# A change to a kernel

A Trainium2 kernel in raw Bass. Each change is traced through the code before it is run; then its result is given, and at the end why.

## The kernel

This version passes the check below. Parts that the changes do not touch are left out, as marked.

~~~python
from contextlib import ExitStack
import concourse.bass as bass
from concourse import mybir
ALU = mybir.AluOpType
ACT = mybir.ActivationFunctionType
AX = mybir.AxisListType
F32 = mybir.dt.float32
F32R = mybir.dt.float32r
BF16 = mybir.dt.bfloat16
U32 = mybir.dt.uint32
P = 128
STAGES = 5
class Tile:
    def __init__(self, i, offset):
        self.i, self.offset = i, offset
        self.parity = offset % 2
        self.n = 2 * i + offset
        self.fixed = isinstance(i, int)
    def has_before(self, back):
        return self.offset >= back
    def count(self, per=1, k=None, back=0):
        return per * (self.n - back) + (per if k is None else k)
    def turns(self, per, back=0):
        return per * (self.i + (self.offset - back) // 2 + 1)
def pipeline(engine, tiles, step):
    def fixed(k):
        return [Tile(0, k - s) if 0 <= k - s < tiles else None for s in range(STAGES)]
    first = STAGES - 1
    full = tiles - first
    assert full % 2 == 0 and first % 2 == 0
    for k in range(first):
        step(fixed(k))
    with engine.Fori(0, full // 2) as i:
        for odd in range(2):
            step([Tile(i, first + odd - s) for s in range(STAGES)])
    for k in range(tiles, tiles + first):
        step(fixed(k))
def audio_tower(nc, x, taps, wq, bq, wk, bk, wv, bv, gamma, beta, wr, br, w1, b1, w2, b2, out, w_dram):
    BATCH, TIME, C = x.shape
    T = TIME // 2
    E, _, H = w1.shape
    J = 4
    TILES = BATCH // J
    N = J * T
    PAIRS = E // 2
    DK = wq.shape[1]
    SCALE = float(DK) ** -0.5
    EPS = 1e-5
    MASKED = -1e32
    LOWEST = -3.0e38
    EARLY = 6
    assert T == P and 2 * C == P and H == P and N == 512 and DK == C and E == 8
    with ExitStack() as ctx:
        ctx.enter_context(nc.allow_non_contiguous_dma(reason="biases of a few KiB, loaded once"))
        def sb(name, shape, dt=F32):
            return ctx.enter_context(nc.sbuf_tensor(name, shape, dt))
        def bank(name):
            return ctx.enter_context(nc.psum_tensor(name, [P, 512], F32))
        def sem(name):
            return ctx.enter_context(nc.semaphore(name))
# ... lines 61 to 66 left out
        taps_sb = sb("taps_sb", [P, 3])
# ... lines 68 to 74 left out
        gamma_sb = sb("gamma_sb", [P, 1])
        beta_sb = sb("beta_sb", [P, 1])
        beta_row = sb("beta_row", [C, P])
        wr_sb = sb("wr_sb", [P, E])
        wr_g = sb("wr_g", [P, E])
        wr_hl = sb("wr_hl", [P, 2, E], F32R)
        br_sb = sb("br_sb", [P, E])
        br_f = sb("br_f", [P, E])
        w1_sb = sb("w1_sb", [P, E, H])
        w1_g = sb("w1_g", [P, E, H])
        w1_hi = sb("w1_hi", [P, E, H], F32R)
        w1_lo = sb("w1_lo", [P, E, H], F32R)
        b1_sb = sb("b1_sb", [P, E])
        b1_f = sb("b1_f", [P, E])
        w2_sb = sb("w2_sb", [P, E, C])
        b2_sb = sb("b2_sb", [P, PAIRS])
        x_sb = sb("x_sb", [P, BATCH, 3, C])
        y_sb = [sb(f"y_sb{i}", [P, 4, J, C]) for i in range(2)]
        z_sb = sb("z_sb", [P, 2, J, C])
        h_sb = [sb(f"h_sb{i}", [P, J, C]) for i in range(2)]
        hb_sb = [sb(f"hb_sb{i}", [P, J, C]) for i in range(2)]
        h2_all = sb("h2_all", [P, BATCH, C])
        stats1 = sb("stats1", [P, J, 6])
        mom1 = sb("mom1", [P, J, 2])
# ... lines 99 to 101 left out
        xh1 = sb("xh1", [P, J, C])
        split1 = sb("split1", [P, J, 2, C])
# ... lines 104 to 141 left out
        small = bank("small")
        hidden = [bank(f"hidden{i}") for i in range(2)]
        expert = [bank(f"expert{i}") for i in range(2)]
        taps_in = sem("taps_in")
        attn_in = sem("attn_in")
        ffn_in = sem("ffn_in")
        x_ends = sem("x_ends")
        x_in = [sem(f"x_in{i}") for i in range(4)]
        edges = sem("edges")
        consts = sem("consts")
        folded = sem("folded")
        attn_w_ready = sem("attn_w_ready")
        ffn_w_ready = sem("ffn_w_ready")
        w_step = sem("w_step")
        y_ready = sem("y_ready")
        y_shifted = [sem(f"y_shifted{i}") for i in range(2)]
        z_ready = sem("z_ready")
        blur_step = sem("blur_step")
        h_ready = sem("h_ready")
        hb_ready = sem("hb_ready")
        stats1_ready = sem("stats1_ready")
        mom1_ready = sem("mom1_ready")
        ve1_ready = sem("ve1_ready")
        rstd1_ready = sem("rstd1_ready")
        centred1_ready = sem("centred1_ready")
        xh1_ready = sem("xh1_ready")
        hi1_ready = sem("hi1_ready")
        split1_ready = sem("split1_ready")
        x1_turned = sem("x1_turned")
# ... lines 171 to 212 left out
        X_GROUPS = ((0, 1), (1, 2), (2, 4), (4, TILES))
        ATTN_LOADS = 9
        FFN_LOADS = 13
        def tile_of(whole, c):
            return whole[:, bass.ds(J * c.n, J)]
        block = ctx.enter_context(nc.Block())
        @block.sync
        def _(sp):
            rows = x.rearrange("b (t r) c -> t b r c", r=2)
            def load_group(g):
                lo, hi = J * X_GROUPS[g][0], J * X_GROUPS[g][1]
                for a, b in ((0, 112), (112, T - 1)):
                    own = rows[a:b, lo:hi]
                    three = bass.AP(tensor=own.tensor, offset=own.offset, ap=[*own.ap[:2], [1, 3 * C]])
                    sp.dma_start(x_sb[a:b, lo:hi].rearrange("t b r c -> t b (r c)"), three).then_inc(x_in[g], 16)
            load_group(0)
            sp.dma_start(x_sb[T - 1:T, :, 0:2], rows[T - 1:T]).then_inc(x_ends, 16)
            sp.dma_start(x_sb[T - 1:T, :, 2], rows[T - 1:T, :, 1]).then_inc(x_ends, 16)
            for g in range(1, len(X_GROUPS)):
                load_group(g)
            sp.wait_ge(edges, 4)
            def step(stages):
                smooth, project, attend, route, close = stages
                if smooth:
                    c = smooth
                    y = y_sb[c.parity]
                    sp.wait_ge(y_ready, c.count())
                    for a, b in ((0, 112), (112, T - 1)):
                        sp.dma_start(y[a + 1:b + 1, 0], y[a:b, 2]).then_inc(y_shifted[c.parity], 16)
                        sp.dma_start(y[a:b, 3], y[a + 1:b + 1, 1]).then_inc(y_shifted[c.parity], 16)
                if route:
                    c = route
                    sp.wait_ge(w_t_ready, c.count())
                    sp.dma_start(w_dram[c.parity].rearrange("(a t) -> a t", t=T), w_t[:]).then_inc(w_spilled[c.parity], 16)
                    sp.wait_ge(w_spilled[c.parity], c.turns(16))
                    for half in range(2):
                        sp.dma_start(
                            w_bc[c.parity][half * C:(half + 1) * C],
                            w_dram[c.parity].rearrange("(p h t) -> h p t", h=2, t=N)[half].unsqueeze(0).to_broadcast([C, PAIRS, N]),
                        ).then_inc(w_spread[c.parity], 16)
                if close:
                    c = close
                    sp.wait_ge(o_ready, c.count())
                    sp.dma_start(
                        out.rearrange("(n j) t c -> n t j c", j=J)[bass.ds(c.n, 1), :, :, :].rearrange("n t j c -> (n t) j c")
                        if not c.fixed else out[c.n * J:(c.n + 1) * J].rearrange("j t c -> t j c"),
                        tile_of(h2_all, c)).then_inc(stored, 16)
            pipeline(sp, TILES, step)
            sp.wait_ge(stored, 16 * TILES)
        @block.gpsimd
        def _(pool):
            nc.gpsimd.memset(minus_half[:], -0.5)
            for m in (ident, ident16, mask16, two_ident):
                nc.gpsimd.memset(m[:], 0.0).then_inc(consts, 1)
            pool.wait_ge(consts, 4)
            for m in (ident, ident16):
                nc.gpsimd.affine_select(out=m[:], in_=m[:], compare_op=ALU.not_equal, fill=1.0, base=0,
                                        pattern=[[-1, P]], channel_multiplier=1).then_inc(consts, 1)
            nc.gpsimd.affine_select(out=mask16[:], in_=mask16[:], compare_op=ALU.is_ge, fill=MASKED, base=0,
                                    pattern=[[0, J], [-1, T]], channel_multiplier=1).then_inc(consts, 1)
            nc.gpsimd.affine_select(out=two_ident[:], in_=two_ident[:], compare_op=ALU.not_equal, fill=1.0,
                                    base=0, pattern=[[-1, C]], channel_multiplier=1).then_inc(consts, 1)
            pool.wait_ge(consts, 8)
            nc.gpsimd.affine_select(out=two_ident[:], in_=two_ident[:], compare_op=ALU.not_equal, fill=1.0,
                                    base=-C, pattern=[[-1, C]], channel_multiplier=1).then_inc(consts, 1)
            pool.wait_ge(taps_in, 16)
            def centre(c, mom, mom_ready, h, centred, centred_ready, ve, ve_ready, rstd, rstd_ready, xh_ready):
                pool.wait_ge(ve_ready, c.count())
                if c.has_before(1):
                    pool.wait_ge(xh_ready, c.count(back=1))
                nc.gpsimd.tensor_tensor(rstd[:], ve[:], minus_half[:], ALU.pow).then_inc(rstd_ready, 1)
                pool.wait_ge(mom_ready, c.count())
                nc.gpsimd.tensor_tensor(centred[:], h, mom[:, :, 0:1].to_broadcast([P, J, C]),
                                        ALU.subtract).then_inc(centred_ready, 1)
            def step(stages):
                smooth, project, attend, route, close = stages
                if project:
                    c = project
                    pool.wait_ge(h_ready, c.count())
                    if not c.has_before(1):
                        pool.wait_ge(attn_in, 16 * ATTN_LOADS)
                    if c.has_before(2):
                        pool.wait_ge(h2_ready, c.count(back=2))
                    nc.gpsimd.tensor_tensor(hb_sb[c.parity][:], h_sb[c.parity][:],
                                            bv_sb[:].unsqueeze(1).to_broadcast([P, J, C]), ALU.add).then_inc(hb_ready, 1)
                if close:
                    c = close
                    pool.wait_ge(yw_ready, c.count(PAIRS, 2))
                    nc.gpsimd.tensor_tensor(y01[:], yw[0][:], yw[1][:], ALU.add).then_inc(sum_step, 1)
                if smooth:
                    pool.wait_ge(y_shifted[smooth.parity], smooth.turns(64))
                    if smooth.has_before(1):
                        pool.wait_ge(h_ready, smooth.count(back=1))
                if close:
                    c = close
                    pool.wait_ge(yw_ready, c.count(PAIRS, 3))
                    pool.wait_ge(sum_step, c.count(3, 1))
                    nc.gpsimd.tensor_tensor(y012[:], y01[:], yw[2][:], ALU.add).then_inc(sum_step, 1)
                if smooth:
                    c = smooth
                    nc.gpsimd.tensor_scalar(z_sb[:], y_sb[c.parity][:, 0:2], taps_sb[:, 0:1], None,
                                            ALU.mult).then_inc(z_ready, 1)
                if close:
                    c = close
                    pool.wait_ge(yw_ready, c.count(PAIRS, 4))
                    pool.wait_ge(sum_step, c.count(3, 2))
                    nc.gpsimd.tensor_tensor(y_sum[:], y012[:], yw[3][:], ALU.add).then_inc(sum_step, 1)
                if attend:
                    centre(attend, mom2, mom2_ready, tile_of(h2_all, attend), centred2, centred2_ready, ve2, ve2_ready, rstd2,
                           rstd2_ready, xh2_ready)
                if smooth:
                    centre(smooth, mom1, mom1_ready, h_sb[smooth.parity][:], centred1, centred1_ready, ve1, ve1_ready, rstd1,
                           rstd1_ready, xh1_ready)
            pipeline(pool, TILES, step)
        @block.scalar
        def _(act):
            act.dma_start(taps_sb[:], taps.unsqueeze(0).to_broadcast([P, 3])).then_inc(taps_in, 16)
            halves = (slice(0, C), slice(C, P))
            for half in halves:
                act.dma_start(wqk[half, 0:DK], wq).then_inc(attn_in, 16)
                act.dma_start(wqk[half, DK:2 * DK], wk).then_inc(attn_in, 16)
                act.dma_start(wv_sb[half], wv).then_inc(attn_in, 16)
            act.dma_start(bqk[0:DK], bq.unsqueeze(1)).then_inc(attn_in, 16)
            act.dma_start(bqk[DK:P], bk.unsqueeze(1)).then_inc(attn_in, 16)
            act.dma_start(bv_sb[:], bv.unsqueeze(0).to_broadcast([P, C])).then_inc(attn_in, 16)
            for half in halves:
                act.dma_start(w1_sb[half], w1.rearrange("e c h -> c e h")).then_inc(ffn_in, 16)
                act.dma_start(gamma_sb[half], gamma.unsqueeze(1)).then_inc(ffn_in, 16)
                act.dma_start(beta_sb[half], beta.unsqueeze(1)).then_inc(ffn_in, 16)
                act.dma_start(wr_sb[half], wr).then_inc(ffn_in, 16)
            act.dma_start(br_sb[:], br.unsqueeze(0).to_broadcast([P, E])).then_inc(ffn_in, 16)
            act.dma_start(b1_sb[:], b1.rearrange("e h -> h e")).then_inc(ffn_in, 16)
            act.dma_start(w2_sb[:], w2.rearrange("e h c -> h e c")).then_inc(ffn_in, 16)
            for i, half in enumerate(halves):
                act.dma_start(b2_sb[half], b2.rearrange("(p h) c -> h c p", h=2)[i]).then_inc(ffn_in, 16)
            def gelu(c, e):
                act.wait_ge(hidden_done, c.count(E, e + 1))
                if not c.has_before(1) and e == 0:
                    act.wait_ge(ffn_w_ready, 1)
                if c.has_before(1):
                    act.wait_ge(expert_done, c.count(PAIRS, e // 2 + 1, back=1))
                nc.scalar.activation(g_sb[e][:], hidden[e % 2][:], ACT.Gelu, bias=b1_f[:, e:e + 1]).then_inc(g_ready, 1)
            def step(stages):
                smooth, project, attend, route, close = stages
                if route:
                    c = route
                    act.wait_ge(x2_turned, c.count())
                    nc.scalar.activation(x2t[c.parity][:], turned[:], ACT.Copy).then_inc(x2t_ready, 1)
                if close:
                    for e in range(EARLY, E):
                        gelu(close, e)
                if project:
                    c = project
                    act.wait_ge(x1_turned, c.count())
                    if c.has_before(1):
                        act.wait_ge(v_done, c.count(back=1))
                    nc.scalar.activation(x1t[:], turned[:], ACT.Copy).then_inc(x1t_ready, 1)
                if attend:
                    c = attend
                    act.wait_ge(top_ready, c.count())
                    if c.has_before(1):
                        act.wait_ge(probs_turned, c.count(back=1))
                    for j in range(J):
                        nc.scalar.activation(probs[:, j], mixed[:, j * T:(j + 1) * T], ACT.Exp,
                                             bias=top[c.parity][:, j:j + 1]).then_inc(probs_ready, 1)
                if route:
                    c = route
                    act.wait_ge(gap_ready, c.count())
                    nc.scalar.activation(tanh_gap[:], gap[:], ACT.Tanh, scale=0.5).then_inc(tanh_ready, 1)
                if attend:
                    c = attend
                    act.wait_ge(probs_turned, c.count())
                    if c.has_before(1):
                        act.wait_ge(attn_done, c.count(back=1))
                    nc.scalar.activation(probs_t[:].rearrange("p j t -> p (j t)"), turned[:], ACT.Copy).then_inc(probs_t_ready, 1)
                if project:
                    c = project
                    act.wait_ge(qk_done, c.count())
                    if c.has_before(1):
                        act.wait_ge(scores_done, c.count(back=1))
                    nc.scalar.activation(qt[:], mixed[0:DK], ACT.Identity, bias=bqk[0:DK], scale=SCALE)
                    nc.scalar.activation(kt[:], mixed[DK:P], ACT.Identity, bias=bqk[DK:P]).then_inc(qk_ready, 1)
                    act.wait_ge(v_done, c.count())
                    if c.has_before(1):
                        act.wait_ge(v_ready, c.count(back=1))
                    nc.scalar.activation(v_part[:], values[:].rearrange("p (j s c) -> p j s c", j=J, s=2)[:, :, 0],
                                         ACT.Copy).then_inc(v_part_ready, 1)
                if route:
                    for e in range(EARLY):
                        gelu(route, e)
            pipeline(act, TILES, step)
        @block.vector
        def _(dve):
            V = nc.vector
            for y in y_sb:
                V.memset(y[:, 0], 0.0).then_inc(edges, 1)
                V.memset(y[:, 3], 0.0).then_inc(edges, 1)
            for e in range(E):
                V.memset(iota[:, e:e + 1], float(e))
            for i in range(2):
                V.memset(v_sb[i][:, :, C:C + 1], 1.0)
            def prepare_attention():
                dve.wait_ge(attn_in, 16 * ATTN_LOADS)
                V.tensor_copy(wqk_hi[:], wqk[:])
                V.tensor_copy(wv_hl[:, 0], wv_sb[:]).then_inc(w_step, 1)
                V.tensor_scalar(bqk[0:DK], bqk[0:DK], SCALE, None, ALU.mult)
                dve.wait_ge(w_step, 1)
                V.tensor_tensor(wqk_lo[:], wqk[:], wqk_hi[:].bitcast(F32), ALU.subtract)
                V.tensor_tensor(wv_hl[:, 1], wv_sb[:], wv_hl[:, 0].bitcast(F32), ALU.subtract).then_inc(attn_w_ready, 1)
            def prepare_experts():
                dve.wait_ge(ffn_in, 16 * FFN_LOADS)
                V.tensor_copy(beta_row[:], beta_sb[0:C].to_broadcast([C, P])).then_inc(folded, 1)
                V.tensor_scalar(wr_g[:], wr_sb[:], gamma_sb[:], None, ALU.mult)
                V.tensor_scalar(w1_g[:], w1_sb[:], gamma_sb[:], None, ALU.mult).then_inc(w_step, 1)
                dve.wait_ge(w_step, 2)
                V.tensor_copy(wr_hl[:, 0], wr_g[:])
                V.tensor_copy(w1_hi[:], w1_g[:]).then_inc(w_step, 1)
                dve.wait_ge(w_step, 3)
                V.tensor_tensor(wr_hl[:, 1], wr_g[:], wr_hl[:, 0].bitcast(F32), ALU.subtract)
                V.tensor_tensor(w1_lo[:], w1_g[:], w1_hi[:].bitcast(F32), ALU.subtract)
                dve.wait_ge(folded, 2)
                V.tensor_tensor(b1_f[:], small[:, 0:E], b1_sb[:], ALU.add)
                V.tensor_tensor(br_f[:], small[:, E:2 * E], br_sb[:], ALU.add).then_inc(ffn_w_ready, 1)
            def combine(c, p):
                dve.wait_ge(expert_done, c.count(PAIRS, p + 1))
                if p == 0:
                    dve.wait_ge(w_spread[c.parity], c.turns(32))
                V.scalar_tensor_tensor(out=yw[p][:], in0=expert[p % 2][:], scalar=b2_sb[:, p:p + 1],
                                       in1=w_bc[c.parity][:, p], op0=ALU.add, op1=ALU.mult).then_inc(yw_ready, 1)
            def statistics(h, stats, stats_ready):
                for j in range(J):
                    last = V.bn_stats(stats[:, j], h[:, j])
                last.then_inc(stats_ready, 1)
            def moments(c, stats, stats_ready, mom, mom_ready, centred_ready):
                dve.wait_ge(edges, 4)
                dve.wait_ge(stats_ready, c.count())
                if c.has_before(1):
                    dve.wait_ge(centred_ready, c.count(back=1))
                for j in range(J):
                    last = V.bn_aggr(mom[:, j], stats[:, j])
                last.then_inc(mom_ready, 1)
            def scale(c, centred, centred_ready, rstd, rstd_ready, xh, xh_ready):
                dve.wait_ge(rstd_ready, c.count())
                dve.wait_ge(centred_ready, c.count())
                V.tensor_tensor(xh[:], centred[:], rstd[:].unsqueeze(2).to_broadcast([P, J, C]), ALU.mult).then_inc(xh_ready, 1)
            def split_xh(c, xh, xh_ready, split, hi_ready, split_ready, was_turned):
                dve.wait_ge(xh_ready, c.count())
                if c.has_before(1):
                    dve.wait_ge(was_turned, c.count(back=1))
                V.tensor_copy(split[:, :, 0].bitcast(F32R), xh[:]).then_inc(hi_ready, 1)
                dve.wait_ge(hi_ready, c.count())
                V.tensor_tensor(split[:, :, 1], xh[:], split[:, :, 0], ALU.subtract).then_inc(split_ready, 1)
            def blur(c, k):
                if k == 1:
                    dve.wait_ge(z_ready, c.count())
                else:
                    dve.wait_ge(blur_step, c.count(2, 1))
                V.scalar_tensor_tensor(out=z_sb[:], in0=y_sb[c.parity][:, k:k + 2], scalar=taps_sb[:, k:k + 1],
                                       in1=z_sb[:], op0=ALU.mult, op1=ALU.add).then_inc(blur_step, 1)
            def step(stages):
                smooth, project, attend, route, close = stages
                logits = small[:].rearrange("p (j c) -> p j c", j=J)
                if project:
                    scale(project, centred1, centred1_ready, rstd1, rstd1_ready, xh1, xh1_ready)
                if smooth:
                    c = smooth
                    if not c.has_before(1):
                        dve.wait_ge(x_ends, 32)
                    if c.fixed:
                        for g, (lo, hi) in enumerate(X_GROUPS):
                            if lo <= c.n < hi:
                                dve.wait_ge(x_in[g], 32)
                    else:
                        dve.wait_ge(x_in[-1], 32)
                    if c.has_before(2):
                        dve.wait_ge(h_ready, c.count(back=2))
                    mine = x_sb[:, bass.ds(J * c.n, J)].rearrange("p j r c -> p r j c")
                    V.tensor_tensor(y_sb[c.parity][:, 1:3], mine[:, 0:2], mine[:, 1:3], ALU.max).then_inc(y_ready, 1)
                    if not c.has_before(1):
                        prepare_attention()
                if project:
                    split_xh(project, xh1, xh1_ready, split1, hi1_ready, split1_ready, x1_turned)
                if close:
                    combine(close, 0)
                if route:
                    c = route
                    dve.wait_ge(lg_done, c.count())
                    V.tensor_tensor(lg_part[:], logits[:, :, 0:E], br_f[:].unsqueeze(1).to_broadcast([P, J, E]),
                                    ALU.add).then_inc(lg_step, 1)
                if route:
                    c = route
                    dve.wait_ge(lg_step, c.count(2, 1))
                    V.tensor_tensor(lg[:], logits[:, :, E:2 * E], lg_part[:], ALU.add).then_inc(lg_step, 1)
                    dve.wait_ge(lg_step, c.count(2))
                if close:
                    combine(close, 1)
                if route:
# ... lines 510 to 513 left out
                    dve.wait_ge(route_step, c.count(5, 1))
                    V.tensor_tensor(gap[:], best[:, :, 0], best[:, :, 1], ALU.subtract).then_inc(gap_ready, 1)
                    for j in range(J):
                        last = V.max_index(which[:, j], best[:, j], lg[:, j])
# ... lines 518 to 520 left out
                if route:
# ... lines 522 to 529 left out
                    V.tensor_scalar(share[:, 0], tanh_gap[:], 0.5, 0.5, ALU.mult, ALU.add)
                    V.tensor_scalar(share[:, 1], tanh_gap[:], -0.5, 0.5, ALU.mult, ALU.add).then_inc(route_step, 1)
                if close:
                    combine(close, 3)
                if route:
                    c = route
                    dve.wait_ge(route_step, c.count(5, 4))
                    V.tensor_tensor(hot_w[:], hot[:], share[:].unsqueeze(3).to_broadcast([P, 2, J, E]),
                                    ALU.mult).then_inc(route_step, 1)
                    dve.wait_ge(route_step, c.count(5))
                    if c.has_before(1):
                        dve.wait_ge(w_turned, c.count(back=1))
                    V.tensor_tensor(w_sb[:].rearrange("p e j -> p j e"), hot_w[:, 0], hot_w[:, 1],
                                    ALU.add).then_inc(w_sb_ready, 1)
                if smooth:
                    blur(smooth, 1)
                if project:
                    c = project
                    dve.wait_ge(v_part_ready, c.count())
                    if c.has_before(2):
                        dve.wait_ge(attn_done, c.count(back=2))
                    V.tensor_tensor(v_sb[c.parity][:, :, 0:C], values[:].rearrange("p (j s c) -> p j s c", j=J, s=2)[:, :, 1],
                                    v_part[:], ALU.add).then_inc(v_ready, 1)
                if attend:
                    c = attend
                    dve.wait_ge(attn_done, c.count())
                    V.reciprocal(rsum[:], small[:].rearrange("p (j c) -> p j c", j=J)[:, :, C]).then_inc(rsum_ready, 1)
                if smooth:
                    blur(smooth, 2)
# ... lines 559 to 565 left out
                                                      scalar=rsum[:, j:j + 1], in1=hb_sb[c.parity][:, j],
                                                      op0=ALU.mult, op1=ALU.add)
                    last.then_inc(h2_ready, 1)
                    dve.wait_ge(h2_ready, c.count())
                if smooth:
                    c = smooth
                    dve.wait_ge(blur_step, c.count(2))
                    if c.has_before(2):
                        dve.wait_ge(hb_ready, c.count(back=2))
                    V.tensor_tensor(h_sb[c.parity][:], z_sb[:, 0], z_sb[:, 1], ALU.max).then_inc(h_ready, 1)
                if attend:
                    c = attend
                    statistics(tile_of(h2_all, c), stats2, stats2_ready)
                if route:
                    c = route
                    dve.wait_ge(w_turned, c.count())
                    if c.has_before(1):
                        dve.wait_ge(w_spilled[1 - c.parity], c.turns(16, back=1))
                    V.tensor_copy(w_t[:], values[0:E * J, 0:T]).then_inc(w_t_ready, 1)
                if attend:
                    c = attend
                    moments(c, stats2, stats2_ready, mom2, mom2_ready, centred2_ready)
                if smooth:
                    c = smooth
                    dve.wait_ge(h_ready, c.count())
                    statistics(h_sb[c.parity], stats1, stats1_ready)
                if attend:
                    c = attend
                    dve.wait_ge(mom2_ready, c.count())
                    V.tensor_scalar(ve2[:], mom2[:, :, 1], 1.0 + EPS, EPS * EPS, ALU.mult, ALU.add).then_inc(ve2_ready, 1)
                if smooth:
                    c = smooth
                    moments(c, stats1, stats1_ready, mom1, mom1_ready, centred1_ready)
                    dve.wait_ge(mom1_ready, c.count())
                    if c.has_before(1):
                        dve.wait_ge(rstd1_ready, c.count(back=1))
                    V.tensor_scalar(ve1[:], mom1[:, :, 1], EPS, None, ALU.add).then_inc(ve1_ready, 1)
                    if not c.has_before(1):
                        prepare_experts()
                if project:
                    c = project
                    dve.wait_ge(scores_done, c.count())
                    if c.has_before(2):
                        dve.wait_ge(probs_ready, c.count(J, back=2))
                    V.tensor_reduce(top[c.parity][:], mixed[:].rearrange("p (j t) -> p j t", j=J), AX.X, ALU.max,
                                    negate=True).then_inc(top_ready, 1)
                if close:
                    c = close
                    dve.wait_ge(closed, c.count())
                    V.tensor_tensor(tile_of(h2_all, c), values[:, 0:J * C].rearrange("p (j c) -> p j c", j=J),
                                    tile_of(h2_all, c), ALU.add).then_inc(o_ready, 1)
                if attend:
                    scale(attend, centred2, centred2_ready, rstd2, rstd2_ready, xh2, xh2_ready)
                    split_xh(attend, xh2, xh2_ready, split2, hi2_ready, split2_ready, x2_turned)
            pipeline(dve, TILES, step)
        @block.tensor
        def _(pe):
            MM = nc.tensor.matmul
            def up(c, e):
                if not c.has_before(1) and e == 0:
                    pe.wait_ge(ffn_w_ready, 1)
                pe.wait_ge(x2t_ready, c.count())
                if e >= 2:
                    pe.wait_ge(g_ready, c.count(E, e - 1))
                elif c.has_before(1):
                    pe.wait_ge(g_ready, c.count(E, E - 1 + e, back=1))
                x2 = x2t[c.parity][:]
                MM(hidden[e % 2][:], w1_hi[:, e], x2, start=True, stop=False)
                MM(hidden[e % 2][:], w1_lo[:, e], x2, start=False, stop=True).then_inc(hidden_done, 1)
            def down(c, p):
                pe.wait_ge(g_ready, c.count(E, 2 * p + 2))
                if p >= 2:
                    pe.wait_ge(yw_ready, c.count(PAIRS, p - 1))
                elif c.has_before(1):
                    pe.wait_ge(yw_ready, c.count(PAIRS, PAIRS - 1 + p, back=1))
                for half in range(2):
                    e = 2 * p + half
                    last = MM(expert[p % 2][half * C:(half + 1) * C], w2_sb[:, e], g_sb[e][:], start=True, stop=True)
                last.then_inc(expert_done, 1)
            def turn(blocks, done):
                for j in range(J):
                    last = nc.tensor.transpose(turned[:, j * T:(j + 1) * T], blocks[:, j], ident[:])
                last.then_inc(done, 1)
            def step(stages):
                smooth, project, attend, route, close = stages
                if smooth and not smooth.has_before(1):
                    pe.wait_ge(folded, 1)
                    for e in range(E):
                        MM(small[:, e:e + 1], w1_sb[0:C, e], beta_sb[0:C], start=True, stop=True)
                    MM(small[:, E:2 * E], beta_row[:], wr_sb[0:C], start=True, stop=True).then_inc(folded, 1)
                    pe.wait_ge(consts, 9)
                if route:
# ... lines 658 to 664 left out
                if route:
# ... lines 666 to 668 left out
                    if not c.has_before(1):
                        pe.wait_ge(ffn_w_ready, 1)
                    for j in range(J):
                        last = MM(small[:, j * T:j * T + 2 * E], x2t[c.parity][:, j * T:(j + 1) * T],
                                  wr_hl[:].rearrange("p s e -> p (s e)"), start=True, stop=True)
                    last.then_inc(lg_done, 1)
                if project:
                    c = project
                    pe.wait_ge(split1_ready, c.count())
                    if c.has_before(2):
                        pe.wait_ge(x2t_ready, c.count(back=2))
                    turn(split1[:].rearrange("p j s c -> p j (s c)"), x1_turned)
                if close:
# ... lines 682 to 705 left out
                if project:
                    c = project
                    if c.has_before(1):
                        pe.wait_ge(probs_ready, c.count(J, back=1))
                    MM(mixed[:], wqk_hi[:], x1t[:], start=True, stop=False)
                    MM(mixed[:], wqk_lo[:], x1t[:], start=False, stop=True).then_inc(qk_done, 1)
                if attend:
# ... lines 713 to 715 left out
                    if c.has_before(1):
                        pe.wait_ge(lg_step, c.count(2, back=1))
                    for j in range(J):
                        last = MM(small[:, j * T:j * T + C + 1], probs_t[:, j], v_sb[c.parity][:, j], start=True, stop=True)
# ... lines 720 to 753 left out
_INS = ["x", "L0_tok_blur_kernel", "L0_attn_Wq", "L0_attn_bq", "L0_attn_Wk", "L0_attn_bk", "L0_attn_Wv", "L0_attn_bv",
        "L0_ffn_gamma", "L0_ffn_beta", "L0_ffn_Wr", "L0_ffn_br", "L0_ffn_W1", "L0_ffn_b1", "L0_ffn_W2", "L0_ffn_b2"]
def kernel(**inputs):
# ... lines 757 to 761 left out
    for name in _INS:
        a = np.ascontiguousarray(inputs[name])
        arrays[f"in_{name}"] = a
        args.append(nc.dram_tensor(f"in_{name}", a.shape, mybir.dt.from_np(a.dtype), kind="ExternalInput").ap())
    batch, time, channels = inputs["x"].shape
    out = nc.dram_tensor("out", (batch, time // 2, channels), F32, kind="ExternalOutput").ap()
    w_dram = nc.dram_tensor("w_dram", (2, 8 * 512), F32, kind="Internal").ap()
# ... lines 769 to 771 left out
~~~

## The check

Each version is built for the chip and then run in the instruction-level simulator with its race detector on. The run must end, and the outputs must be finite and agree with the reference within bounds. A version can fail by a data race, a semaphore race, a deadlock, NaN or inf, wrong values, a read of memory that it has not written, or a refusal by the build. The simulator fills memory that was never written with NaN and refuses most reads of bytes that still belong to an earlier tile.

## Change 1, to the kernel above

~~~diff
--- before.py
+++ after.py
@@ -89,7 +89,7 @@
         w2_sb = sb("w2_sb", [P, E, C])
         b2_sb = sb("b2_sb", [P, PAIRS])
         x_sb = sb("x_sb", [P, BATCH, 3, C])
-        y_sb = [sb(f"y_sb{i}", [P, 4, J, C]) for i in range(2)]
+        y_all = sb("y_all", [P, 4, BATCH, C])
         z_sb = sb("z_sb", [P, 2, J, C])
         h_sb = [sb(f"h_sb{i}", [P, J, C]) for i in range(2)]
         hb_sb = [sb(f"hb_sb{i}", [P, J, C]) for i in range(2)]
@@ -154,8 +154,7 @@
         ffn_w_ready = sem("ffn_w_ready")
         w_step = sem("w_step")
         y_ready = sem("y_ready")
-        y_shifted = [sem(f"y_shifted{i}") for i in range(2)]
-        z_ready = sem("z_ready")
+        y_shifted = [sem(f"y_shifted{i}") for i in range(4)]
         blur_step = sem("blur_step")
         h_ready = sem("h_ready")
         hb_ready = sem("hb_ready")
@@ -225,21 +224,23 @@
                     own = rows[a:b, lo:hi]
                     three = bass.AP(tensor=own.tensor, offset=own.offset, ap=[*own.ap[:2], [1, 3 * C]])
                     sp.dma_start(x_sb[a:b, lo:hi].rearrange("t b r c -> t b (r c)"), three).then_inc(x_in[g], 16)
+            def shift_group(g):
+                lo, hi = J * X_GROUPS[g][0], J * X_GROUPS[g][1]
+                sp.wait_ge(y_ready, g + 1)
+                for a, b in ((0, 112), (112, T - 1)):
+                    sp.dma_start(y_all[a + 1:b + 1, 0, lo:hi], y_all[a:b, 2, lo:hi]).then_inc(y_shifted[g], 16)
+                    sp.dma_start(y_all[a:b, 3, lo:hi], y_all[a + 1:b + 1, 1, lo:hi]).then_inc(y_shifted[g], 16)
             load_group(0)
             sp.dma_start(x_sb[T - 1:T, :, 0:2], rows[T - 1:T]).then_inc(x_ends, 16)
             sp.dma_start(x_sb[T - 1:T, :, 2], rows[T - 1:T, :, 1]).then_inc(x_ends, 16)
-            for g in range(1, len(X_GROUPS)):
-                load_group(g)
-            sp.wait_ge(edges, 4)
+            load_group(1)
+            sp.wait_ge(edges, 2)
+            for g in range(len(X_GROUPS)):
+                shift_group(g)
+                if g + 2 < len(X_GROUPS):
+                    load_group(g + 2)
             def step(stages):
                 smooth, project, attend, route, close = stages
-                if smooth:
-                    c = smooth
-                    y = y_sb[c.parity]
-                    sp.wait_ge(y_ready, c.count())
-                    for a, b in ((0, 112), (112, T - 1)):
-                        sp.dma_start(y[a + 1:b + 1, 0], y[a:b, 2]).then_inc(y_shifted[c.parity], 16)
-                        sp.dma_start(y[a:b, 3], y[a + 1:b + 1, 1]).then_inc(y_shifted[c.parity], 16)
                 if route:
                     c = route
                     sp.wait_ge(w_t_ready, c.count())
@@ -261,6 +262,17 @@
             sp.wait_ge(stored, 16 * TILES)
         @block.gpsimd
         def _(pool):
+            halves = (slice(0, C), slice(C, P))
+            for half in halves:
+                pool.dma_start(w1_sb[half], w1.rearrange("e c h -> c e h")).then_inc(ffn_in, 16)
+                pool.dma_start(gamma_sb[half], gamma.unsqueeze(1)).then_inc(ffn_in, 16)
+                pool.dma_start(beta_sb[half], beta.unsqueeze(1)).then_inc(ffn_in, 16)
+                pool.dma_start(wr_sb[half], wr).then_inc(ffn_in, 16)
+            pool.dma_start(br_sb[:], br.unsqueeze(0).to_broadcast([P, E])).then_inc(ffn_in, 16)
+            pool.dma_start(b1_sb[:], b1.rearrange("e h -> h e")).then_inc(ffn_in, 16)
+            pool.dma_start(w2_sb[:], w2.rearrange("e h c -> h e c")).then_inc(ffn_in, 16)
+            for i, half in enumerate(halves):
+                pool.dma_start(b2_sb[half], b2.rearrange("(p h) c -> h c p", h=2)[i]).then_inc(ffn_in, 16)
             nc.gpsimd.memset(minus_half[:], -0.5)
             for m in (ident, ident16, mask16, two_ident):
                 nc.gpsimd.memset(m[:], 0.0).then_inc(consts, 1)
@@ -275,7 +287,6 @@
             pool.wait_ge(consts, 8)
             nc.gpsimd.affine_select(out=two_ident[:], in_=two_ident[:], compare_op=ALU.not_equal, fill=1.0,
                                     base=-C, pattern=[[-1, C]], channel_multiplier=1).then_inc(consts, 1)
-            pool.wait_ge(taps_in, 16)
             def centre(c, mom, mom_ready, h, centred, centred_ready, ve, ve_ready, rstd, rstd_ready, xh_ready):
                 pool.wait_ge(ve_ready, c.count())
                 if c.has_before(1):
@@ -299,21 +310,9 @@
                     c = close
                     pool.wait_ge(yw_ready, c.count(PAIRS, 2))
                     nc.gpsimd.tensor_tensor(y01[:], yw[0][:], yw[1][:], ALU.add).then_inc(sum_step, 1)
-                if smooth:
-                    pool.wait_ge(y_shifted[smooth.parity], smooth.turns(64))
-                    if smooth.has_before(1):
-                        pool.wait_ge(h_ready, smooth.count(back=1))
-                if close:
-                    c = close
                     pool.wait_ge(yw_ready, c.count(PAIRS, 3))
                     pool.wait_ge(sum_step, c.count(3, 1))
                     nc.gpsimd.tensor_tensor(y012[:], y01[:], yw[2][:], ALU.add).then_inc(sum_step, 1)
-                if smooth:
-                    c = smooth
-                    nc.gpsimd.tensor_scalar(z_sb[:], y_sb[c.parity][:, 0:2], taps_sb[:, 0:1], None,
-                                            ALU.mult).then_inc(z_ready, 1)
-                if close:
-                    c = close
                     pool.wait_ge(yw_ready, c.count(PAIRS, 4))
                     pool.wait_ge(sum_step, c.count(3, 2))
                     nc.gpsimd.tensor_tensor(y_sum[:], y012[:], yw[3][:], ALU.add).then_inc(sum_step, 1)
@@ -335,16 +334,6 @@
             act.dma_start(bqk[0:DK], bq.unsqueeze(1)).then_inc(attn_in, 16)
             act.dma_start(bqk[DK:P], bk.unsqueeze(1)).then_inc(attn_in, 16)
             act.dma_start(bv_sb[:], bv.unsqueeze(0).to_broadcast([P, C])).then_inc(attn_in, 16)
-            for half in halves:
-                act.dma_start(w1_sb[half], w1.rearrange("e c h -> c e h")).then_inc(ffn_in, 16)
-                act.dma_start(gamma_sb[half], gamma.unsqueeze(1)).then_inc(ffn_in, 16)
-                act.dma_start(beta_sb[half], beta.unsqueeze(1)).then_inc(ffn_in, 16)
-                act.dma_start(wr_sb[half], wr).then_inc(ffn_in, 16)
-            act.dma_start(br_sb[:], br.unsqueeze(0).to_broadcast([P, E])).then_inc(ffn_in, 16)
-            act.dma_start(b1_sb[:], b1.rearrange("e h -> h e")).then_inc(ffn_in, 16)
-            act.dma_start(w2_sb[:], w2.rearrange("e h c -> h e c")).then_inc(ffn_in, 16)
-            for i, half in enumerate(halves):
-                act.dma_start(b2_sb[half], b2.rearrange("(p h) c -> h c p", h=2)[i]).then_inc(ffn_in, 16)
             def gelu(c, e):
                 act.wait_ge(hidden_done, c.count(E, e + 1))
                 if not c.has_before(1) and e == 0:
@@ -404,9 +393,8 @@
         @block.vector
         def _(dve):
             V = nc.vector
-            for y in y_sb:
-                V.memset(y[:, 0], 0.0).then_inc(edges, 1)
-                V.memset(y[:, 3], 0.0).then_inc(edges, 1)
+            V.memset(y_all[:, 0], 0.0).then_inc(edges, 1)
+            V.memset(y_all[:, 3], 0.0).then_inc(edges, 1)
             for e in range(E):
                 V.memset(iota[:, e:e + 1], float(e))
             for i in range(2):
@@ -419,20 +407,30 @@
                 dve.wait_ge(w_step, 1)
                 V.tensor_tensor(wqk_lo[:], wqk[:], wqk_hi[:].bitcast(F32), ALU.subtract)
                 V.tensor_tensor(wv_hl[:, 1], wv_sb[:], wv_hl[:, 0].bitcast(F32), ALU.subtract).then_inc(attn_w_ready, 1)
-            def prepare_experts():
-                dve.wait_ge(ffn_in, 16 * FFN_LOADS)
-                V.tensor_copy(beta_row[:], beta_sb[0:C].to_broadcast([C, P])).then_inc(folded, 1)
-                V.tensor_scalar(wr_g[:], wr_sb[:], gamma_sb[:], None, ALU.mult)
-                V.tensor_scalar(w1_g[:], w1_sb[:], gamma_sb[:], None, ALU.mult).then_inc(w_step, 1)
-                dve.wait_ge(w_step, 2)
-                V.tensor_copy(wr_hl[:, 0], wr_g[:])
-                V.tensor_copy(w1_hi[:], w1_g[:]).then_inc(w_step, 1)
-                dve.wait_ge(w_step, 3)
-                V.tensor_tensor(wr_hl[:, 1], wr_g[:], wr_hl[:, 0].bitcast(F32), ALU.subtract)
-                V.tensor_tensor(w1_lo[:], w1_g[:], w1_hi[:].bitcast(F32), ALU.subtract)
-                dve.wait_ge(folded, 2)
-                V.tensor_tensor(b1_f[:], small[:, 0:E], b1_sb[:], ALU.add)
-                V.tensor_tensor(br_f[:], small[:, E:2 * E], br_sb[:], ALU.add).then_inc(ffn_w_ready, 1)
+            def prepare_experts(part):
+                if part == 0:
+                    dve.wait_ge(ffn_in, 16 * FFN_LOADS)
+                    V.tensor_copy(beta_row[:], beta_sb[0:C].to_broadcast([C, P])).then_inc(folded, 1)
+                    V.tensor_scalar(wr_g[:], wr_sb[:], gamma_sb[:], None, ALU.mult)
+                    V.tensor_scalar(w1_g[:], w1_sb[:], gamma_sb[:], None, ALU.mult).then_inc(w_step, 1)
+                if part == 1:
+                    dve.wait_ge(w_step, 2)
+                    V.tensor_copy(wr_hl[:, 0], wr_g[:])
+                    V.tensor_copy(w1_hi[:], w1_g[:]).then_inc(w_step, 1)
+                if part == 2:
+                    dve.wait_ge(w_step, 3)
+                    V.tensor_tensor(wr_hl[:, 1], wr_g[:], wr_hl[:, 0].bitcast(F32), ALU.subtract)
+                    V.tensor_tensor(w1_lo[:], w1_g[:], w1_hi[:].bitcast(F32), ALU.subtract)
+                    dve.wait_ge(folded, 2)
+                    V.tensor_tensor(b1_f[:], small[:, 0:E], b1_sb[:], ALU.add)
+                    V.tensor_tensor(br_f[:], small[:, E:2 * E], br_sb[:], ALU.add).then_inc(ffn_w_ready, 1)
+            def pool_pairs(g):
+                lo, hi = J * X_GROUPS[g][0], J * X_GROUPS[g][1]
+                if g == 0:
+                    dve.wait_ge(x_ends, 32)
+                dve.wait_ge(x_in[g], 32)
+                mine = x_sb[:, lo:hi].rearrange("p b r c -> p r b c")
+                V.tensor_tensor(y_all[:, 1:3, lo:hi], mine[:, 0:2], mine[:, 1:3], ALU.max).then_inc(y_ready, 1)
             def combine(c, p):
                 dve.wait_ge(expert_done, c.count(PAIRS, p + 1))
                 if p == 0:
@@ -444,7 +442,7 @@
                     last = V.bn_stats(stats[:, j], h[:, j])
                 last.then_inc(stats_ready, 1)
             def moments(c, stats, stats_ready, mom, mom_ready, centred_ready):
-                dve.wait_ge(edges, 4)
+                dve.wait_ge(edges, 2)
                 dve.wait_ge(stats_ready, c.count())
                 if c.has_before(1):
                     dve.wait_ge(centred_ready, c.count(back=1))
@@ -463,35 +461,26 @@
                 dve.wait_ge(hi_ready, c.count())
                 V.tensor_tensor(split[:, :, 1], xh[:], split[:, :, 0], ALU.subtract).then_inc(split_ready, 1)
             def blur(c, k):
-                if k == 1:
-                    dve.wait_ge(z_ready, c.count())
+                y = y_all[:, k:k + 2, bass.ds(J * c.n, J)]
+                if k == 0:
+                    if c.fixed:
+                        for g, (lo, hi) in enumerate(X_GROUPS):
+                            if c.n == lo:
+                                dve.wait_ge(y_shifted[g], 64)
+                    V.tensor_scalar(z_sb[:], y, taps_sb[:, 0:1], None, ALU.mult).then_inc(blur_step, 1)
                 else:
-                    dve.wait_ge(blur_step, c.count(2, 1))
-                V.scalar_tensor_tensor(out=z_sb[:], in0=y_sb[c.parity][:, k:k + 2], scalar=taps_sb[:, k:k + 1],
-                                       in1=z_sb[:], op0=ALU.mult, op1=ALU.add).then_inc(blur_step, 1)
+                    dve.wait_ge(blur_step, c.count(3, k))
+                    V.scalar_tensor_tensor(out=z_sb[:], in0=y, scalar=taps_sb[:, k:k + 1],
+                                           in1=z_sb[:], op0=ALU.mult, op1=ALU.add).then_inc(blur_step, 1)
             def step(stages):
                 smooth, project, attend, route, close = stages
                 logits = small[:].rearrange("p (j c) -> p j c", j=J)
                 if project:
                     scale(project, centred1, centred1_ready, rstd1, rstd1_ready, xh1, xh1_ready)
+                if project:
+                    split_xh(project, xh1, xh1_ready, split1, hi1_ready, split1_ready, x1_turned)
                 if smooth:
-                    c = smooth
-                    if not c.has_before(1):
-                        dve.wait_ge(x_ends, 32)
-                    if c.fixed:
-                        for g, (lo, hi) in enumerate(X_GROUPS):
-                            if lo <= c.n < hi:
-                                dve.wait_ge(x_in[g], 32)
-                    else:
-                        dve.wait_ge(x_in[-1], 32)
-                    if c.has_before(2):
-                        dve.wait_ge(h_ready, c.count(back=2))
-                    mine = x_sb[:, bass.ds(J * c.n, J)].rearrange("p j r c -> p r j c")
-                    V.tensor_tensor(y_sb[c.parity][:, 1:3], mine[:, 0:2], mine[:, 1:3], ALU.max).then_inc(y_ready, 1)
-                    if not c.has_before(1):
-                        prepare_attention()
-                if project:
-                    split_xh(project, xh1, xh1_ready, split1, hi1_ready, split1_ready, x1_turned)
+                    blur(smooth, 0)
                 if close:
                     combine(close, 0)
                 if route:
@@ -569,7 +558,7 @@
                     dve.wait_ge(h2_ready, c.count())
                 if smooth:
                     c = smooth
-                    dve.wait_ge(blur_step, c.count(2))
+                    dve.wait_ge(blur_step, c.count(3))
                     if c.has_before(2):
                         dve.wait_ge(hb_ready, c.count(back=2))
                     V.tensor_tensor(h_sb[c.parity][:], z_sb[:, 0], z_sb[:, 1], ALU.max).then_inc(h_ready, 1)
@@ -600,8 +589,11 @@
                     if c.has_before(1):
                         dve.wait_ge(rstd1_ready, c.count(back=1))
                     V.tensor_scalar(ve1[:], mom1[:, :, 1], EPS, None, ALU.add).then_inc(ve1_ready, 1)
-                    if not c.has_before(1):
-                        prepare_experts()
+                    if c.fixed and c.n + 1 < len(X_GROUPS):
+                        pool_pairs(c.n + 1)
+                        if c.n == 0:
+                            prepare_attention()
+                        prepare_experts(c.n)
                 if project:
                     c = project
                     dve.wait_ge(scores_done, c.count())
@@ -617,6 +609,8 @@
                 if attend:
                     scale(attend, centred2, centred2_ready, rstd2, rstd2_ready, xh2, xh2_ready)
                     split_xh(attend, xh2, xh2_ready, split2, hi2_ready, split2_ready, x2_turned)
+            dve.wait_ge(taps_in, 16)
+            pool_pairs(0)
             pipeline(dve, TILES, step)
         @block.tensor
         def _(pe):
~~~

### Trace

1. The diff in order.
- `y_sb[2]` becomes `y_all` [P, 4, BATCH, C].
- `y_shifted` becomes four semaphores, one per group, and `z_ready` goes.
- SP gains `shift_group` and interleaved loads, waits `edges` 2, and loses its per-tile shifts.
- Pool gains the 13 `ffn_in` loads; it loses `taps_in`, the `y_shifted`/`h_ready` waits and the first blur tap.
- Activation loses the 13 loads.
- DVE: two memsets of `y_all`; `prepare_experts` in three parts; new `pool_pairs(g)`; `edges` 2 in `moments`; `blur` with k = 0; `blur_step` three per tile; the max moved out of the smooth block; `pool_pairs` and preparation moved after `ve1`; `taps_in` and `pool_pairs(0)` before the pipeline.

2. Names and counts. The loads on Pool are 2*4 + 3 + 2 = 13, matching `FFN_LOADS = 13`, all on `ffn_in`. Activation keeps its own `halves` and 9 `attn_in` loads (2*3 + 3). The moved loads do not cast or transpose, so the Pool queue may carry them. `edges` gets two increments, and both waits ask 2. `y_all` grows the space by 4*BATCH*64*4 bytes less 8192; BATCH and many tensors are not printed, so no total can be formed.

3. Does SP deadlock with DVE? SP issues groups 0 and 1, waits `edges` 2, then `y_ready` 1, which `pool_pairs(0)` gives once `x_ends` and `x_in[0]` are in. It shifts group 0 and issues load 2. `y_ready` 2 comes from `pool_pairs(1)` at the end of smooth tile 0, needing `x_in[1]`, already issued. Then load 3 is issued. `y_ready` 3 needs `x_in[2]`, issued; `y_ready` 4 needs `x_in[3]`, issued. No cycle. The first `w_t_ready` wait of SP comes after all four shifts, in its pipeline, and those depend only on smooth tiles 0 to 2. Tile 2's end on DVE follows attend 0, which needs no SP step. Closed.

4. `blur_step`. Tile n gets 3n+1, 3n+2, 3n+3. `c.count(3, 1)` at k = 1 is 3n+1, `c.count(3, 2)` is 3n+2, and `c.count(3)` before the max is 3n+3. All on DVE, in order. z_sb is now touched by DVE only; the next tile's k = 0 write follows the `h_ready` wait in front of `statistics`, so the read of z_sb has finished. `rstd`, `mom1` and `xh1` keep their waits.

5. `taps_sb` is read by DVE only, and DVE waits `taps_in` 16 before the pipeline; the Pool wait went with its only printed reader. The removed `h_ready` back=2 wait guarded reuse of `y_sb` by parity; `y_all` has no reuse, so that need is gone.

6. Who orders the shifts before the blur reads? The shift of group g writes `y_all[..., 0, lo:hi]` and `y_all[..., 3, lo:hi]` and increments `y_shifted[g]` to 4*16 = 64. The only printed wait is in `blur` at k = 0: `if c.fixed:` then `if c.n == lo: dve.wait_ge(y_shifted[g], 64)`. By hand:
- step 0, smooth n = 0, fixed, lo 0: waits group 0.
- step 1, n = 1: waits group 1.
- step 2, n = 2: waits group 2 (tiles 2 and 3).
- step 3, n = 3: no lo equals 3, covered by group 2.
- loop, odd = 0, first trip: `Tile(i, 4)`, n = 2*i + 4 = 4. Here `i` is the Fori value, so `isinstance(i, int)` is false and `fixed` is False. Group 3, lo = 4, gets no wait.
- epilogue: smooth is None, since k >= tiles.

So no printed line waits on `y_shifted[3]` at all.

7. Could another edge order group 3? DVE's `pool_pairs(3)` at the end of n = 2 raises `y_ready` to 4; SP then issues the four DMAs and goes on to its steps without waiting for them. At step 4, `blur(smooth, 0)` reads `y_all[:, 0:2, 16:20]`, whose row 0 is what those DMAs write. DVE has so far waited on nothing that SP completes after them: `w_spread` is first waited in `combine(close, 0)`, which comes after `blur(smooth, 0)` in the same step. `w_spilled` is a back=1 wait at route tile 1, also later in step 4. The Trainium skill (DMA: Bandwidth & Descriptors) states that completion is not FIFO per issuing engine and that the ordering available is the DMA's own completion semaphore. Pool no longer waits on `y_shifted` either. The removed code waited per tile through `smooth.turns(64)`; that protection is lost for tiles 4 onward. The read and the DMA write are unordered. In time the DMA may well land first, yet nothing enforces it. Partly left out: DVE step; those lines are unchanged by the diff, and the printed old waits on the shifts stood on Pool.

8. `prepare_experts(c.n)`: is `small` still intact at part 2? PE writes `small[:, 0:8]` and `small[:, 8:16]` at its smooth tile 0. DVE now reads them at smooth n = 2, step 2. In that step attend is tile 0: PE writes `small[:, j * T:j * T + C + 1]`, so j = 0 covers columns 0 to 64, with `start=True`. DVE waits `attn_done` 1 before its reciprocal of `small`, earlier in step 2 than part 2. So when `b1_f` and `br_f` are formed, columns 0 to 15 certainly hold attention sums. Both folded biases are wrong on every schedule. The accesses are ordered by `attn_done`, so this is not a race but finite wrong values, seen only when outputs are compared. `ffn_w_ready` still arrives in step 2, before route tile 0 in step 3, so it causes no hang.

9. `w_step`: attention gives 1, part 0 gives 2, part 1 gives 3; the waits 1, 2, 3 agree. `folded`: DVE 1, PE 2, agree.

10. Weighing. Two faults stand: the missing wait on `y_shifted[3]`, an unordered DMA write and DVE read in every schedule by structure, which the race detector meets during the run at tile 4; and the overwritten `small`, certain too but visible only at the final comparison. The first to be reported should be the data race on `y_all`. Forecast: a data race, with wrong values as the runner-up.

Verdict before the run: it fails with a data race (chance of passing: 2 in 100).

### Result

The version failed with a data race.

~~~text
RaceCondition: Single-core race (core 0)
READ(y_all) without proper synchronization with prior op WRITE(y_all) that updates y_shifted3 to 16, but this READ only waited on y_shifted3 >= 0. The prior op is SDMA packets on HWDGE queue of SP (qSPDynamicHW) engines 0,1,2,3,4,5,6,7,8,9,10,11,12,13,14,15 (#22 on engine 0).
Prior Instruction I-79 :  SP DMACopy wait:S[y_ready]>=4 out=[dt.float32@y_all_set+9216:[[8192, 112], [1, 1024]]] in=[dt.float32@y_all_set+5120:[[8192, 112], [1, 1024]]] queue=qSPDynamicHW mode=Copy oob_is_err=True cce_op=AluOpType.bypass single_packet=False ant_dge_precooked=False  update:S[y_shifted3]+=16
Current Instruction I-1033 : DVE TensorScalarPtr out=[dt.float32@z_sb_set:[[512, 128], [1, 512]]] in=[dt.float32@y_all_set:R[DVE_tmp_1040][[8192, 128], [2048, 2], [1, 256]], dt.float32@taps_sb_set:[[3, 128], [1, 1]]] op0=AluOpType.mult reverse0=False op1=AluOpType.bypass reverse1=False apply_transpose=False is_tensor_scalar_addr=False is_scalar_tensor_tensor=False is_tensor_tensor_scan=False negate_second_output=False  update:S[blur_step]++1
~~~

## Trying a fix

Steps 6 and 7: I-79 writes group 3 in `y_all` and updates `y_shifted3`; I-1033, the k = 0 tap, waited on `y_shifted3 >= 0`. The non-fixed branch needs `y_shifted[-1]` at 64. Step 8's overwritten `small` needs its readers moved to part 1, before `top_ready` releases attend 0.

~~~diff
--- before.py
+++ after.py
@@ -418,11 +418,11 @@
                     V.tensor_copy(wr_hl[:, 0], wr_g[:])
                     V.tensor_copy(w1_hi[:], w1_g[:]).then_inc(w_step, 1)
+                    dve.wait_ge(folded, 2)
+                    V.tensor_tensor(b1_f[:], small[:, 0:E], b1_sb[:], ALU.add)
+                    V.tensor_tensor(br_f[:], small[:, E:2 * E], br_sb[:], ALU.add)
                 if part == 2:
                     dve.wait_ge(w_step, 3)
                     V.tensor_tensor(wr_hl[:, 1], wr_g[:], wr_hl[:, 0].bitcast(F32), ALU.subtract)
-                    V.tensor_tensor(w1_lo[:], w1_g[:], w1_hi[:].bitcast(F32), ALU.subtract)
-                    dve.wait_ge(folded, 2)
-                    V.tensor_tensor(b1_f[:], small[:, 0:E], b1_sb[:], ALU.add)
-                    V.tensor_tensor(br_f[:], small[:, E:2 * E], br_sb[:], ALU.add).then_inc(ffn_w_ready, 1)
+                    V.tensor_tensor(w1_lo[:], w1_g[:], w1_hi[:].bitcast(F32), ALU.subtract).then_inc(ffn_w_ready, 1)
             def pool_pairs(g):
                 lo, hi = J * X_GROUPS[g][0], J * X_GROUPS[g][1]
@@ -468,4 +468,6 @@
                             if c.n == lo:
                                 dve.wait_ge(y_shifted[g], 64)
+                    else:
+                        dve.wait_ge(y_shifted[-1], 64)
                     V.tensor_scalar(z_sb[:], y, taps_sb[:, 0:1], None, ALU.mult).then_inc(blur_step, 1)
                 else:
~~~

All four DMAs of group 3 must land before the first loop read. The biases are read in step 1, ahead of `top_ready` for tile 0, on which attend 0 depends through `probs_t`. `folded` 2 needs only part 0, so no cycle arises. `ffn_w_ready` still rises once, after every prepared weight. No space is added. The remaining risk is an edge in the left-out lines that rested on a removed wait. Chance of passing: 88 in 100.

The patched version passed the check.

The patched version passed in the simulator and was not run on a chip. The wait cures the race and gives up only a read of group 3 ahead of its shifts; repeated on later loop trips, it adds no order. One wait between tiles 3 and 4 would also do. That attend 0 depends on `top_ready` through `probs_t` rests partly on left-out PE lines. No run tested the `small` hunk alone, so its need is argued from code.

## Why change 1 failed

A read of DMA-written bytes has to be ordered after that DMA's completion, and the Trainium skill (DMA: Bandwidth & Descriptors) names as the ordering available a wait for the full count of the completion semaphore. The wait may stand on another engine. Before the change, Pool's per-tile `smooth.turns(64)` wait gave that order in the loop too, and `z_ready` carried it to DVE.

A chip is exposed too: a late DMA would leave the blur reading memset zeros or partly shifted rows. DVE's step 3 lies between its fourth `y_ready` increment and the read, but nothing makes the DMAs land by then (not run).

For `small`, a deferred read has to precede the next write to the columns that it reads.

The trace in hindsight. The forecast of a data race was right, and steps 6 and 7 decided it. The message fixes what step 2 left open: a `y_all` row of 8192 elements is 4*32*64, so BATCH is 32 and TILES 8. `y_all` takes 32768 bytes per partition against 8192 before.

Step 8's second fault follows from the printed order, but no message shows it, since the race stopped the run. The patched version forms `b1_f` and `br_f` in part 1 and passed. Step 7 noted left-out DVE lines, and the message confirms that none of them waited on `y_shifted[3]` before this read.

To carry over. When per-tile DMA waits become per-group waits tested with Python conditions such as `if c.fixed` and `c.n == lo`, list each group's first tile and check that one starting inside the runtime loop still has a wait ordered before its first read, in the loop or ahead of it. When a read of a shared PSUM bank is put off to a later pipeline step, check which stage writes that bank in between.
